# A change to a kernel

A Trainium2 kernel in Tile for eight cores. Each change is traced through the code before it is run; then its result is given, and at the end why.

## The inputs

From the reference program:

~~~python
kernel_name = 'mk_xattn_ffn_d1_seqx_r4_e438a9'
~~~

The reference program's inputs, by name, type and shape, before any split over the cores:

~~~text
x: bfloat16 [8, 512, 256]
ctx_1024: bfloat16 [8, 512, 256]
L0_xattn_Wq: bfloat16 [256, 256]
L0_xattn_bq: bfloat16 [256]
L0_xattn_Wk: bfloat16 [256, 256]
L0_xattn_bk: bfloat16 [256]
L0_xattn_Wv: bfloat16 [256, 256]
L0_xattn_bv: bfloat16 [256]
L0_xattn_gamma: bfloat16 [256]
L0_xattn_beta: bfloat16 [256]
L0_ffn_gate_w: bfloat16 [8, 256]
L0_ffn_expert_w: bfloat16 [8, 256, 256]
~~~

## The kernel

This version passes the check below.

~~~python
from concourse import bass, mybir
BF = mybir.dt.bfloat16
F32 = mybir.dt.float32
I32 = mybir.dt.int32
U32 = mybir.dt.uint32
ALU = mybir.AluOpType
AF = mybir.ActivationFunctionType
ET = mybir.EngineType
def input_shard_spec():
    sp = (("core_a", "core_b", "hbm"), None, None)
    return {"x": sp, "ctx_1024": sp}
def kernel(tc, ins, outs):
    nc = tc.nc
    with (
        tc.sbuf_pool(name="const", bufs=1) as cp,
        tc.sbuf_pool(name="work", bufs=2) as wp,
        tc.sbuf_pool(name="ptile", bufs=8) as pp,
        tc.psum_pool(name="psum", bufs=1) as sp,
        tc.manual_schedule(),
    ):
        _body(tc, nc, ins, outs[0], cp, wp, pp, sp)
def _body(tc, nc, ins, out, cp, wp, pp, sp):
    x, ctx = ins["x"], ins["ctx_1024"]
    x_sb = cp.tile([128, 4, 256], BF, name="x_sb")
    ctxT = cp.tile([128, 2, 512], BF, name="ctxT")
    wk = cp.tile([128, 2, 256], BF, name="wk")
    wq = cp.tile([128, 2, 256], BF, name="wq")
    wvT = cp.tile([128, 2, 256], BF, name="wvT")
    weT = cp.tile([128, 2, 2048], BF, name="weT")
    rows = cp.tile([1, 2, 16, 2, 16], BF, name="rows")
    bvb = cp.tile([128, 256], BF, name="bvb")
    wkD = cp.tile([128, 2, 16, 2, 16], BF, name="wkD")
    wqD = cp.tile([128, 2, 16, 2, 16], BF, name="wqD")
    gb = cp.tile([128, 2, 256], BF, name="gb")
    gw = cp.tile([8, 256], BF, name="gw")
    xr = x[0].rearrange("(c p) f -> p c f", p=128)
    nc.sync.dma_start(out=x_sb[:, 0, :], in_=xr[:, 0, :])
    nc.scalar.dma_start(out=wk[:], in_=ins["L0_xattn_Wk"][:, :].rearrange("(b p) i -> p b i", p=128))
    nc.sync.dma_start_transpose(out=ctxT[:], in_=ctx[0])
    nc.scalar.dma_start(out=wq[:], in_=ins["L0_xattn_Wq"][:, :].rearrange("(b p) i -> p b i", p=128))
    nc.scalar.dma_start(out=x_sb[:, 1, :], in_=xr[:, 1, :])
    nc.sync.dma_start_transpose(out=wvT[:], in_=ins["L0_xattn_Wv"][:, :])
    nc.sync.dma_start_transpose(out=weT[:], in_=ins["L0_ffn_expert_w"][:, :, :].rearrange("e f h -> (e f) h"))
    one1 = cp.tile([128, 128], BF, name="one1")
    onesm = cp.tile([128, 512], BF, name="onesm")
    ident = cp.tile([128, 128], BF, name="ident")
    negI = cp.tile([128, 128], BF, name="negI")
    iota8 = cp.tile([128, 8], F32, name="iota8")
    iotai = cp.tile([128, 8], I32, name="iotai")
    V = cp.tile([128, 4, 16, 32], BF, name="V")
    xb = cp.tile([128, 4, 256], BF, name="xb")
    st1 = cp.tile([128, 4, 6], F32, name="st1")
    mv1 = cp.tile([128, 4, 2], F32, name="mv1")
    rs1 = cp.tile([128, 4], F32, name="rs1")
    xn = cp.tile([128, 4, 256], BF, name="xn")
    KT = cp.tile([128, 4, 512], BF, name="KT")
    QT = cp.tile([128, 4, 512], BF, name="QT")
    xnT = cp.tile([128, 2, 512], BF, name="xnT")
    biasc = cp.tile([128, 8], F32, name="biasc")
    gT = cp.tile([128, 2, 8], BF, name="gT")
    warm = cp.tile([1, 1], F32, name="warm")
    mhalf = cp.tile([128, 4], F32, name="mhalf")
    chk = cp.tile([128, 4], F32, name="chk")
    okc = cp.tile([128, 4], F32, name="okc")
    o3 = cp.tile([128, 258], BF, name="o3")
    everys = [cp.tile([128, 8, 258 if c == 3 else 256], BF, name="ev%d" % c) for c in range(4)]
    ev3 = everys[3]
    okm = cp.tile([128, 1], BF, name="okm")
    flag = cp.tile([1, 1], I32, name="flag")
    nc.vector.memset(one1[:], 1.0)
    nc.vector.memset(onesm[:], 1.0)
    nc.vector.memset(mhalf[:], -0.5)
    nc.scalar.activation(out=warm[:], in_=one1[0:1, 0:1], func=AF.Exp)
    nc.gpsimd.dma_start(out=rows[:, 0], in_=ins["L0_xattn_bk"][:].rearrange("(h d) -> h d", d=16).unsqueeze(1).to_broadcast([16, 2, 16]).unsqueeze(0))
    nc.gpsimd.dma_start(out=rows[:, 1], in_=ins["L0_xattn_bq"][:].rearrange("(h d) -> h d", d=16).unsqueeze(1).to_broadcast([16, 2, 16]).unsqueeze(0))
    nc.gpsimd.affine_select(out=ident[:], in_=one1[:], compare_op=ALU.is_equal, fill=0.0, base=0, pattern=[[-1, 128]], channel_multiplier=1)
    nc.gpsimd.dma_start(out=x_sb[:, 2:4, :], in_=xr[:, 2:4, :])
    nc.gpsimd.dma_start(out=bvb[:], in_=ins["L0_xattn_bv"][:].unsqueeze(0).to_broadcast([128, 256]))
    nc.vector.memset(V[:].rearrange("p a b c -> p (a b c)").bitcast(U32), 0)
    def rstd(dst, var):
        nc.vector.tensor_scalar_add(dst, var, 1e-5)
        nc.gpsimd.tensor_tensor(out=dst, in0=dst, in1=mhalf[:, 0 : dst.shape[1]], op=ALU.pow)
    def ln1a(cs):
        for c in cs:
            nc.vector.bn_stats(st1[:, c, :], x_sb[:, c, :])
        for c in cs:
            nc.vector.bn_aggr(mv1[:, c, :], st1[:, c, :])
        lo, hi = cs[0], cs[-1] + 1
        rstd(rs1[:, lo:hi], mv1[:, lo:hi, 1])
    def ln1b(c):
        nc.vector.tensor_scalar(out=xn[:, c, :], in0=x_sb[:, c, :], scalar1=mv1[:, c, 0:1], scalar2=rs1[:, c : c + 1], op0=ALU.subtract, op1=ALU.mult)
    def wdup(ps, dst, src, h0, h1, eng):
        n = (h1 - h0) * 32
        b0 = h0 // 8
        for kb in range(2):
            nc.tensor.matmul(
                ps[:, kb * n : (kb + 1) * n],
                lhsT=src[:, b0, kb * 128 : (kb + 1) * 128],
                rhs=ident[:, 16 * (h0 - 8 * b0) : 16 * (h1 - 8 * b0)].rearrange("p (h d) -> p h d", d=16).unsqueeze(2).to_broadcast([128, h1 - h0, 2, 16]),
                start=True, stop=True, skip_group_check=True,
            )
        if eng is None:
            return
        sv = ps[:, 0 : 2 * n].rearrange("p (k m) -> p k m", k=2)
        dv = dst[:, :, h0:h1].rearrange("p k h j d -> p k (h j d)")
        if eng == "act":
            nc.scalar.activation(out=dv, in_=sv, func=AF.Copy)
        else:
            nc.vector.tensor_copy(dv, sv)
    def bank(i, shape=(128, 512), dt=F32):
        return sp.tile(list(shape), dt, name="b%d" % i, offset=2048 * i)
    def wdev(ps, dst, c):
        nc.vector.tensor_copy(dst[:, :, 4 * c : 4 * c + 4].rearrange("p k h j d -> p k (h j d)"), ps[:, 0:256].rearrange("p (k m) -> p k m", k=2))
    def dup(ap, c):
        return ap[:, 4 * c : 4 * c + 4].rearrange("p h j d -> p (h j d)")
    def dummy(k, n=512, ps=None):
        ps = ps or bank(6)
        for _ in range(k):
            nc.tensor.matmul(ps[:, 0:n], lhsT=onesm[:, 0:128], rhs=onesm[:, 0:n], start=True, stop=True, skip_group_check=True)
    def biases(bps):
        for i in range(2):
            for c in range(4):
                j = 4 * i + c
                nc.tensor.matmul(bps[:, j : j + 1], lhsT=dup(rows[:, i], c), rhs=onesm[0:1, 0:1], start=True, stop=True, skip_group_check=True)
        nc.vector.tensor_copy(biasc[:], bps[:, 0:8])
    def xtr(b, cs):
        n = len(cs) * 128
        ps = bank(b, [128, 2, 256], BF)
        for i, c in enumerate(cs):
            for kb in range(2):
                nc.tensor.transpose(ps[:, kb, i * 128 : (i + 1) * 128], xn[:, c, kb * 128 : (kb + 1) * 128], ident[:])
        nc.vector.tensor_copy(xnT[:, :, cs[0] * 128 : (cs[-1] + 1) * 128], ps[:, :, 0:n])
    pairs = [(0, (0, 1, 2, 3), qq) for qq in range(4)]
    pairs += [(c, (2 * kp, 2 * kp + 1), qh) for c in range(1, 4) for qh in range(2) for kp in range(2)]
    NP = len(pairs)
    def qk(t, S, hls):
        c, kcs, qq = t
        w = 512 // len(kcs)
        for kk, kc in enumerate(kcs):
            for hl in hls:
                o = (hl % 2) * 512 + kk * w
                dst = S[hl // 2][:, o : o + w]
                src = QT[32 * hl : 32 * hl + 32, c, :]
                if c:
                    dst = dst.rearrange("p (q r) -> p q r", r=32)
                    src = src.rearrange("p (r q) -> p q r", q=16)[:, 8 * qq : 8 * qq + 8, :]
                else:
                    src = src[:, qq * 128 : (qq + 1) * 128]
                nc.tensor.matmul(dst, lhsT=KT[32 * hl : 32 * hl + 32, c, kc * 128 : (kc + 1) * 128], rhs=src, start=True, stop=True, skip_group_check=True, tile_position=(32 * hl, 0))
    ring = [0]
    def stile(j=None):
        if j is None:
            j = ring[0] = (ring[0] + 1) % 3
        return sp.tile([128, 1024], F32, name="S%d" % j, offset=4096 * j)
    def ex(S):
        P = pp.tile([128, 1024], BF, name="P")
        nc.scalar.activation(out=P[:], in_=S[:], func=AF.Exp, scale=0.5, bias=-24.0)
        return P
    def pv(acc, P, t):
        c, kcs, qq = t
        w = 512 // len(kcs)
        for kk, kc in enumerate(kcs):
            for hl in range(4):
                o = (hl % 2) * 512 + kk * w
                nc.tensor.matmul(acc[32 * hl : 32 * hl + 32, qq * w : (qq + 1) * w], lhsT=V[:, kc, 4 * c + hl, :], rhs=P[hl // 2][:, o : o + w], start=kc == 0, stop=kc == 3, tile_position=(0, 32 * hl), skip_group_check=True)
    def state(c):
        d = dict(
            zt=wp.tile([128, 16, 32], F32, name="zt%d" % c),
            rec=wp.tile([128, 16], F32, name="rec%d" % c),
            y=wp.tile([128, 256], BF, name="y%d" % c),
            s1=wp.tile([128, 12], F32, name="s1%d" % c),
            m1=wp.tile([128, 2], F32, name="m1%d" % c),
            r1=wp.tile([128, 1], F32, name="r1%d" % c),
            t=wp.tile([128, 256], F32, name="t%d" % c),
            x2=wp.tile([128, 256], BF, name="x2%d" % c),
            s2=wp.tile([128, 6], F32, name="s2%d" % c),
            m2=wp.tile([128, 2], F32, name="m2%d" % c),
            r2=wp.tile([128, 1], F32, name="r2%d" % c),
            sc=wp.tile([128, 8], F32, name="sc%d" % c),
            mx=wp.tile([128, 8], F32, name="mx%d" % c),
            ix=wp.tile([128, 8], U32, name="ix%d" % c),
            oh=wp.tile([128, 8], F32 if c >= 2 else BF, name="oh%d" % c),
            xT=wp.tile([128, 2, 128], BF, name="xT%d" % c),
            o=wp.tile([128, 256], BF, name="o%d" % c),
            sm=wp.tile([128, 1], BF, name="sm%d" % c),
            nt=wp.tile([128, 256], BF, name="nt%d" % c),
            h=wp.tile([128, 256], BF, name="h%d" % c),
            xs=wp.tile([128, 256], F32, name="xs%d" % c),
            gj=wp.tile([128, 16], F32, name="gj%d" % c),
        )
        return d
    def z1(c, d, acc, h):
        zt, rec = d["zt"], d["rec"]
        q = slice(8 * h, 8 * h + 8)
        if c == 0:
            if h == 0:
                nc.vector.transpose(zt[:], acc[:].rearrange("p (r q) -> p q r", q=16))
        else:
            nc.vector.transpose(zt[:, q, :], acc[:, 256 * h : 256 * h + 256].rearrange("p (q r) -> p q r", r=32))
        nc.vector.reciprocal(rec[:, q], zt[:, q, 16])
    def z2(c, d, h, eng):
        zt, rec, y = d["zt"], d["rec"], d["y"]
        q = slice(8 * h, 8 * h + 8)
        f = slice(128 * h, 128 * h + 128)
        eng.tensor_tensor(out=zt[:, q, 0:16], in0=zt[:, q, 0:16], in1=rec[:, q].unsqueeze(2).to_broadcast([128, 8, 16]), op=ALU.mult)
        eng.tensor_tensor(out=y[:, f].rearrange("p (q d) -> p q d", d=16), in0=zt[:, q, 0:16], in1=xn[:, c, f].rearrange("p (q d) -> p q d", d=16), op=ALU.add)
    def z3(d, h):
        nc.vector.bn_stats(d["s1"][:, 6 * h : 6 * h + 6], d["y"][:, 128 * h : 128 * h + 128])
    def stat1(d):
        nc.vector.bn_aggr(d["m1"][:], d["s1"][:])
        rstd(d["r1"][:], d["m1"][:, 1:2])
    def guard(c, d):
        nc.vector.scalar_tensor_tensor(out=d["gj"][:], in0=d["zt"][:, :, 16], scalar=d["m1"][:, 1:2], in1=d["rec"][:], op0=ALU.add, op1=ALU.add, accum_out=chk[:, c : c + 1])
    def guard_row():
        nc.vector.tensor_scalar(out=okc[:], in0=chk[:], scalar1=1e30, scalar2=None, op0=ALU.is_le)
        with nc.allow_low_precision(reason="0 or 1"):
            nc.vector.tensor_reduce(out=o3[:, 256:258], in_=okc[:].unsqueeze(1).to_broadcast([128, 2, 4]), axis=mybir.AxisListType.X, op=ALU.min)
    def x2_pool(c, d):
        nc.vector.tensor_scalar(out=d["nt"][:], in0=d["y"][:], scalar1=d["m1"][:, 0:1], scalar2=d["r1"][:], op0=ALU.subtract, op1=ALU.mult)
        nc.gpsimd.tensor_tensor(out=d["t"][:], in0=d["nt"][:], in1=gb[:, 0, :], op=ALU.mult)
        nc.gpsimd.tensor_tensor(out=d["x2"][:], in0=d["t"][:], in1=xb[:, c, :], op=ALU.add)
    def x2_t(d):
        nc.vector.scalar_tensor_tensor(out=d["t"][:], in0=d["y"][:], scalar=d["m1"][:, 0:1], in1=gb[:, 0, :], op0=ALU.subtract, op1=ALU.mult)
    def x2_dve(c, d, acc_sum):
        with nc.allow_low_precision(reason="row sum feeds a bf16 matmul operand"):
            nc.vector.scalar_tensor_tensor(out=d["x2"][:], in0=d["t"][:], scalar=d["r1"][:], in1=xb[:, c, :], op0=ALU.mult, op1=ALU.add, accum_out=d["sm"][:] if acc_sum else None)
    def stat2(d):
        nc.vector.bn_stats(d["s2"][:], d["x2"][:])
        nc.vector.bn_aggr(d["m2"][:], d["s2"][:])
        rstd(d["r2"][:], d["m2"][:, 1:2])
    def hnorm(d):
        nc.vector.tensor_scalar(out=d["h"][:], in0=d["x2"][:], scalar1=d["m2"][:, 0:1], scalar2=d["r2"][:], op0=ALU.subtract, op1=ALU.mult)
        nc.gpsimd.tensor_tensor(out=d["xs"][:], in0=d["x2"][:], in1=d["h"][:], op=ALU.add)
    def htr(d, b=7):
        tp = bank(b, [128, 2, 128], BF)
        for kb in range(2):
            nc.tensor.transpose(tp[:, kb, :], d["h"][:, kb * 128 : (kb + 1) * 128], ident[:])
        nc.vector.tensor_copy(d["xT"][:], tp[:])
    def gate(d, gps):
        gate_mm(d, gps)
        gate_dve(d, gps)
    def gate_mm(d, gps):
        for kb in range(2):
            nc.tensor.matmul(gps, lhsT=d["xT"][:, kb, :], rhs=gT[:, kb, :], start=kb == 0, stop=kb == 1, skip_group_check=True)
    def gate_dve(d, gps):
        nc.vector.tensor_copy(d["sc"][:], gps)
        nc.vector.max(d["mx"][:], d["sc"][:])
        nc.vector.max_index(d["ix"][:], d["mx"][:], d["sc"][:])
        nc.vector.tensor_scalar(out=d["oh"][:], in0=iota8[:], scalar1=d["ix"][:, 0:1], scalar2=None, op0=ALU.is_equal)
    def ohb_mm(d, es):
        if 0 in es:
            d["ohb"] = bank(7, [128, 8, 128], BF)
            d["xm"] = wp.tile([128, 2, 8, 128], BF, name="xm")
        for e in es:
            nc.tensor.transpose(d["ohb"][:, e, :], d["oh"][:, e : e + 1].to_broadcast([128, 128]), ident[:])
    def ohb_tt(d, n):
        for kb in range(2):
            nc.vector.tensor_tensor(
                out=d["xm"][:, kb, 4 * n : 4 * n + 4, :],
                in0=d["ohb"][:, 4 * n : 4 * n + 4, :],
                in1=d["xT"][:, kb, :].unsqueeze(1).to_broadcast([128, 4, 128]),
                op=ALU.mult,
            )
    def experts_m(d, es, b=7):
        if 0 in es:
            d["sel"] = bank(b)[:, 0:256]
        for e in es:
            for kb in range(2):
                nc.tensor.matmul(d["sel"], lhsT=d["xm"][:, kb, e, :], rhs=weT[:, kb, e * 256 : (e + 1) * 256], start=e == 0 and kb == 0, stop=e == 7 and kb == 1, skip_group_check=True)
    def out_h(d):
        nc.vector.tensor_tensor(out=d["o"][:], in0=d["sel"], in1=d["xs"][:], op=ALU.add)
    def exp_mm(d, n, e_):
        for kb in range(2):
            nc.tensor.matmul(e_, lhsT=d["xT"][:, kb, :], rhs=weT[:, kb, n * 512 : (n + 1) * 512], start=kb == 0, stop=kb == 1, skip_group_check=True)
    def exp_sel(d, n, e_, eng):
        tmp = d["tmp%d" % n] = wp.tile([128, 2, 256], BF, name="tmp%d" % n)
        if eng == "act":
            for i in range(2):
                e = 2 * n + i
                nc.scalar.activation(out=tmp[:, i, :], in_=e_[:, i * 256 : (i + 1) * 256], func=AF.Copy, scale=d["oh"][:, e : e + 1])
        else:
            nc.vector.tensor_tensor(out=tmp[:], in0=e_.rearrange("p (e f) -> p e f", e=2), in1=d["oh"][:, 2 * n : 2 * n + 2].unsqueeze(2).to_broadcast([128, 2, 256]), op=ALU.mult)
    def exp_acc(d, n, sel, start, stop):
        for i in range(2):
            nc.tensor.matmul(sel, lhsT=ident[:], rhs=d["tmp%d" % n][:, i, :], start=start and i == 0, stop=stop and i == 1, skip_group_check=True)
    def send(c, o, eng):
        ev = everys[c]
        cc.remote_dma_broadcast_einops(ev[:], o[:], remote_sem=cc.sems[c], repeat="R p f -> S p R f")
        cc.wait_inc(cc.sems[c], 16, acquire=[ev[:]])
        eng.dma_start(out=out[:, c * 128 : (c + 1) * 128, :].rearrange("r p f -> p r f"), in_=ev[:, :, 0:256])
    def wd(ps, dst, src, c, eng="dve"):
        wdup(ps, dst, src, 4 * c, 4 * c + 4, eng)
    def mbank():
        return bank(7)
    def kmm(i, c, ps, o=0, n=512):
        w, src = ((wkD, ctxT), (wqD, xnT))[i]
        for kb in range(2):
            nc.tensor.matmul(ps[:, 0:n], lhsT=dup(w[:, kb], c), rhs=src[:, kb, o : o + n], start=kb == 0, stop=kb == 1, skip_group_check=True)
    def kev(i, c, ps, o=0, n=512, eng="dve"):
        dst = (KT, QT)[i][:, c, o : o + n]
        bias = biasc[:, 4 * i + c : 4 * i + c + 1]
        if eng == "act":
            nc.scalar.activation(out=dst, in_=ps[:, 0:n], func=AF.Identity, bias=bias, scale=1.0)
        else:
            nc.vector.tensor_scalar(out=dst, in0=ps[:, 0:n], scalar1=bias, scalar2=None, op0=ALU.add)
    def vmm(kc, ps):
        for kb in range(2):
            nc.tensor.matmul(ps, lhsT=ctxT[:, kb, kc * 128 : (kc + 1) * 128], rhs=wvT[:, kb, :], start=kb == 0, stop=kb == 1, skip_group_check=True)
    def vev(kc, ps):
        nc.vector.tensor_tensor(out=V[:, kc, :, 0:16], in0=ps.rearrange("p (h d) -> p h d", h=16), in1=bvb[:].rearrange("p (h d) -> p h d", h=16), op=ALU.add)
    dummy(4)
    ln1a([0])
    wps = bank(4)
    wd(wps, wkD, wk, 0, "act")
    dummy(2)
    ln1b(0)
    biases(bank(7))
    nc.vector.bn_stats(st1[:, 1, :], x_sb[:, 1, :])
    xtr(3, [0])
    wps = bank(5)
    wd(wps, wqD, wq, 0, "act")
    b0, b1, b2 = bank(0), bank(1), bank(2)
    kmm(0, 0, b0, 0, 256)
    kev(0, 0, b0, 0, 256, "act")
    nc.vector.bn_stats(st1[:, 2, :], x_sb[:, 2, :])
    nc.vector.bn_aggr(mv1[:, 1, :], st1[:, 1, :])
    rstd(rs1[:, 1:2], mv1[:, 1:2, 1])
    kmm(0, 0, b1, 256, 256)
    kmm(1, 0, b2, 0, 128)
    kev(1, 0, b2, 0, 128)
    kev(0, 0, b1, 256, 256, "act")
    ln1b(1)
    S = [stile(0), stile(1)]
    qk(pairs[0], S, (0, 1))
    qk(pairs[0], S, (2, 3))
    nc.gpsimd.dma_start(out=gb[:, 0, :], in_=ins["L0_xattn_gamma"][:].unsqueeze(0).to_broadcast([128, 256]))
    nc.vector.bn_stats(st1[:, 3, :], x_sb[:, 3, :])
    for c in (2, 3):
        nc.vector.bn_aggr(mv1[:, c, :], st1[:, c, :])
    xtr(4, [1])
    rstd(rs1[:, 2:4], mv1[:, 2:4, 1])
    b5 = bank(5)
    dummy(2, 512, b5)
    kmm(1, 0, b5, 128, 128)
    kev(1, 0, b5, 128, 128)
    nc.gpsimd.dma_start(out=gb[:, 1, :], in_=ins["L0_xattn_beta"][:].unsqueeze(0).to_broadcast([128, 256]))
    dummy(2, 512)
    ln1b(2)
    ln1b(3)
    nc.gpsimd.dma_start(out=gw[:], in_=ins["L0_ffn_gate_w"][:, :])
    nc.gpsimd.iota(iotai[:], [[1, 8]], base=0, channel_multiplier=0)
    cctx = tc.collective(replica_groups=[list(range(8))], shared_outs=[e[:] for e in everys], sems=4)
    cc = cctx.__enter__()
    T = {}
    D = {}
    accs = {}
    Ps = {}
    def do_pv(k):
        c = pairs[k][0]
        if c not in accs:
            accs[c] = bank(6)
        pv(accs[c], Ps[k], pairs[k])
    def slot(n):
        if n == 0:
            T["wk"] = bank(7)
            wd(T["wk"], wkD, wk, 1, None)
            T["wq"] = bank(4)
            wd(T["wq"], wqD, wq, 1, None)
        elif n == 1:
            xtr(6, [2, 3])
            wdev(T["wk"], wkD, 1)
            T["m"] = bank(5)
            kmm(1, 0, T["m"], 256, 256)
            kev(1, 0, T["m"], 256, 256)
        elif n == 2:
            wdev(T["wq"], wqD, 1)
            T["k"] = bank(6)
            kmm(0, 1, T["k"])
        elif n == 3:
            kev(0, 1, T["k"])
            T["q"] = bank(7)
            kmm(1, 1, T["q"])
        elif n == 4:
            kev(1, 1, T["q"])
            T["v0"] = bank(4)
            vmm(0, T["v0"][:, 0:256])
            vmm(1, T["v0"][:, 256:512])
        elif n == 5:
            vev(0, T["v0"][:, 0:256])
            vev(1, T["v0"][:, 256:512])
            T["v1"] = bank(7)
            vmm(2, T["v1"][:, 0:256])
            vmm(3, T["v1"][:, 256:512])
            nc.vector.memset(V[:, :, :, 16:17], 1.0)
        elif n == 6:
            vev(2, T["v1"][:, 0:256])
            vev(3, T["v1"][:, 256:512])
            for c in range(4):
                nc.gpsimd.tensor_tensor(out=xb[:, c, :], in0=x_sb[:, c, :], in1=gb[:, 1, :], op=ALU.add)
        elif n == 7:
            do_pv(0)
            T["m"] = bank(7)
            wd(T["m"], wkD, wk, 2)
            nc.vector.tensor_copy(iota8[:], iotai[:])
            nc.vector.tensor_scalar(out=negI[:], in0=ident[:], scalar1=-1.0 / 256.0, scalar2=None, op0=ALU.mult)
        elif n == 8:
            do_pv(1)
            do_pv(2)
            T["m"] = bank(7)
            wd(T["m"], wqD, wq, 2)
        elif n == 9:
            do_pv(3)
            T["m"] = bank(7)
            kmm(0, 2, T["m"])
            kev(0, 2, T["m"])
        elif n == 10:
            d = D[0] = state(0)
            z1(0, d, accs[0], 0)
            z1(0, d, accs[0], 1)
            T["m"] = bank(7)
            kmm(1, 2, T["m"])
            kev(1, 2, T["m"])
            z2(0, d, 0, nc.gpsimd)
            z2(0, d, 1, nc.gpsimd)
        elif n == 11:
            do_pv(4)
        elif n == 12:
            T["m"] = bank(7)
            wd(T["m"], wkD, wk, 3)
            do_pv(5)
            z3(D[0], 0)
            z3(D[0], 1)
            stat1(D[0])
        elif n == 13:
            D[1] = state(1)
            z1(1, D[1], accs[1], 0)
            T["m"] = bank(7)
            wd(T["m"], wqD, wq, 3)
            x2_pool(0, D[0])
            z2(1, D[1], 0, nc.gpsimd)
        elif n == 14:
            do_pv(6)
            T["m"] = bank(7)
            kmm(0, 3, T["m"])
            kev(0, 3, T["m"])
        elif n == 15:
            T["m"] = bank(7)
            kmm(1, 3, T["m"])
            kev(1, 3, T["m"])
            stat2(D[0])
            z3(D[1], 0)
        elif n == 16:
            do_pv(7)
            gps = bank(7)
            for b in range(2):
                nc.tensor.matmul(gps[:, b * 8 : b * 8 + 8], lhsT=gw[:, b * 128 : (b + 1) * 128], rhs=ident[0:8, 0:8], start=True, stop=True, skip_group_check=True)
            nc.vector.tensor_copy(gT[:], gps[:, 0:16].rearrange("p (b e) -> p b e", b=2))
            z1(1, D[1], accs[1], 1)
            hnorm(D[0])
            z2(1, D[1], 1, nc.gpsimd)
        elif n == 17:
            htr(D[0])
        elif n == 18:
            do_pv(8)
            gate(D[0], bank(7)[:, 0:8])
            z3(D[1], 1)
            stat1(D[1])
        elif n == 19:
            guard(0, D[0])
            x2_pool(1, D[1])
        elif n == 20:
            do_pv(9)
            ohb_mm(D[0], range(8))
            D[2] = state(2)
            z1(2, D[2], accs[2], 0)
            ohb_tt(D[0], 0)
            ohb_tt(D[0], 1)
            z2(2, D[2], 0, nc.gpsimd)
        elif n == 21:
            guard(1, D[1])
        elif n == 22:
            do_pv(10)
            stat2(D[1])
            experts_m(D[0], (0, 1))
        elif n == 23:
            experts_m(D[0], (2, 3))
            z3(D[2], 0)
        elif n == 24:
            do_pv(11)
            experts_m(D[0], (4, 5))
            hnorm(D[1])
        elif n == 25:
            experts_m(D[0], (6, 7))
            z1(2, D[2], accs[2], 1)
            z2(2, D[2], 1, nc.vector)
        elif n == 26:
            do_pv(12)
            out_h(D[0])
            send(0, D[0]["o"], nc.sync)
            z3(D[2], 1)
            stat1(D[2])
        elif n == 27:
            htr(D[1])
            x2_t(D[2])
        elif n == 28:
            do_pv(13)
            D[3] = state(3)
            z1(3, D[3], accs[3], 0)
            gate(D[1], bank(7)[:, 0:8])
            x2_dve(2, D[2], False)
            z2(3, D[3], 0, nc.gpsimd)
        elif n == 29:
            stat2(D[2])
            guard(2, D[2])
        elif n == 30:
            do_pv(14)
            ohb_mm(D[1], range(8))
            hnorm(D[2])
            ohb_tt(D[1], 0)
            ohb_tt(D[1], 1)
            z3(D[3], 0)
        elif n == 31:
            htr(D[2], 4)
    for k in range(NP):
        nS = None
        early_ = k < 3
        P0 = ex(S[0])
        if k + 1 < NP:
            if early_:
                nS = [stile(0), stile(1)]
            else:
                if k == 3:
                    ring[0] = 1
                nS = [stile(), stile()]
            qk(pairs[k + 1], nS, (0, 1) if early_ else (0, 1, 2, 3))
        slot(2 * k)
        P1 = ex(S[1])
        if early_:
            qk(pairs[k + 1], nS, (2, 3))
        Ps[k] = (P0, P1)
        S = nS
        slot(2 * k + 1)
    d2, d3 = D[2], D[3]
    do_pv(15)
    bank4 = bank(4)[:, 0:8]
    gate_mm(d2, bank4)
    z1(3, d3, accs[3], 1)
    z2(3, d3, 1, nc.vector)
    gate_dve(d2, bank4)
    z3(d3, 1)
    stat1(d3)
    x2_t(d3)
    guard(3, d3)
    guard_row()
    b2 = [bank(0), bank(1), bank(2), bank(3)]
    for n in range(4):
        exp_mm(d2, n, b2[n][:])
        exp_sel(d2, n, b2[n][:], "act")
    experts_m(D[1], range(4), 5)
    x2_dve(3, d3, True)
    sel2 = bank(4)
    m = mbank()
    for kb in range(2):
        sl = m[:, kb * 128 : (kb + 1) * 128]
        nc.tensor.matmul(sl, lhsT=d3["x2"][:, kb * 128 : (kb + 1) * 128], rhs=ident[:], start=True, stop=False, skip_group_check=True)
        nc.tensor.matmul(sl, lhsT=d3["sm"][:].to_broadcast([128, 128]), rhs=negI[:], start=False, stop=True, skip_group_check=True)
    nc.vector.tensor_copy(d3["xT"][:], m[:, 0:256].rearrange("p (k q) -> p k q", k=2))
    experts_m(D[1], range(4, 8), 5)
    gate(d3, bank(6)[:, 0:8])
    stat2(d3)
    out_h(D[1])
    send(1, D[1]["o"], nc.sync)
    for n in range(2):
        exp_acc(d2, n, sel2[:, 0:256], n == 0, n == 3)
    b3 = [bank(0), bank(1), bank(2), bank(3)]
    sel = bank(7)[:, 0:256]
    nc.tensor.matmul(sel, lhsT=ident[:], rhs=d3["x2"][:], start=True, stop=False, skip_group_check=True)
    exp_mm(d3, 0, b3[0][:])
    exp_mm(d3, 1, b3[1][:])
    for n in range(2, 4):
        exp_acc(d2, n, sel2[:, 0:256], n == 0, n == 3)
    d2["sel"] = sel2[:, 0:256]
    out_h(d2)
    send(2, d2["o"], nc.sync)
    exp_mm(d3, 2, b3[2][:])
    exp_mm(d3, 3, b3[3][:])
    for n in range(4):
        exp_sel(d3, n, b3[n][:], ("dve", "act")[n % 2])
    for n in range(4):
        exp_acc(d3, n, sel, False, n == 3)
    mr = wp.tile([128, 1], F32, name="mr")
    xq = wp.tile([128, 256], BF, name="xq")
    nc.vector.tensor_tensor(out=mr[:], in0=d3["m2"][:, 0:1], in1=d3["r2"][:], op=ALU.mult)
    nc.vector.tensor_scalar(out=xq[:], in0=d3["x2"][:], scalar1=mr[:], scalar2=None, op0=ALU.subtract)
    nc.vector.scalar_tensor_tensor(out=o3[:, 0:256], in0=sel, scalar=d3["r2"][:], in1=xq[:], op0=ALU.mult, op1=ALU.add)
    send(3, o3, nc.sync)
    cctx.__exit__(None, None, None)
    with nc.allow_low_precision(reason="0 or 1"):
        nc.vector.tensor_reduce(out=okm[:], in_=ev3[:, :, 256], axis=mybir.AxisListType.X, op=ALU.min)
    fps = bank(7)[0:1, 0:1]
    nc.tensor.matmul(fps, lhsT=okm[:], rhs=onesm[:, 0:1], start=True, stop=True, skip_group_check=True)
    nc.vector.tensor_scalar(out=flag[:], in0=fps, scalar1=127.5, scalar2=None, op0=ALU.is_lt)
    fv = nc.values_load(flag[:], min_val=0, max_val=1)
    QTf = QT[:].rearrange("p c q -> p (c q)")
    KTf = KT[:].rearrange("p c q -> p (c q)")
    xnf = xn[:].rearrange("p c f -> p (c f)")
    xbf = xb[:].rearrange("p c f -> p (c f)")
    def exact_chunk(c, V2, oall):
        Qc = wp.tile([128, 512], BF, name="e_q")
        Kc = wp.tile([128, 512], BF, name="e_k")
        Vc = wp.tile([128, 4, 128], BF, name="e_v")
        nc.gpsimd.tensor_copy(Qc[:], QTf[:, bass.ds(c * 512, 512)])
        nc.gpsimd.tensor_copy(Kc[:], KTf[:, bass.ds(c * 512, 512)])
        nc.gpsimd.tensor_copy(Vc[:], V2[:].rearrange("p k h d -> p k (h d)")[:, :, bass.ds(c * 128, 128)])
        acc = bank(6)
        for hl in range(4):
            g = slice(32 * hl, 32 * hl + 32)
            for qt in range(4):
                S = bank(qt % 2)
                nc.tensor.matmul(S[:], lhsT=Qc[g, qt * 128 : (qt + 1) * 128], rhs=Kc[g, :], start=True, stop=True, skip_group_check=True, tile_position=(32 * hl, 0))
                s_ok = wp.tile([128, 512], F32, name="e_ok")
                okn = wp.tile([128, 512], I32, name="e_okn")
                mxr = wp.tile([128, 1], F32, name="e_mx")
                P = wp.tile([128, 512], BF, name="e_p")
                PT = wp.tile([128, 4, 128], BF, name="e_pt")
                nc.gpsimd.memset(s_ok[:], float("-inf"))
                s_sb = wp.tile([128, 512], F32, name="e_s")
                nc.scalar.activation(out=s_sb[:], in_=S[:], func=AF.Copy)
                nc.vector.tensor_tensor(out=okn[:], in0=s_sb[:], in1=s_sb[:], op=ALU.is_equal)
                nc.vector.copy_predicated(s_ok[:], okn[:], s_sb[:])
                nc.vector.tensor_reduce(out=mxr[:], in_=s_ok[:], axis=mybir.AxisListType.X, op=ALU.max)
                nc.gpsimd.tensor_scalar(out=mxr[:], in0=mxr[:], scalar1=-0.5, scalar2=None, op0=ALU.mult)
                nc.scalar.activation(out=P[:], in_=s_ok[:], func=AF.Exp, bias=mxr[:], scale=0.5)
                tp = bank(2 + qt % 2, [128, 4, 128], BF)
                for kc in range(4):
                    nc.tensor.transpose(tp[:, kc, :], P[:, kc * 128 : (kc + 1) * 128], ident[:])
                nc.vector.tensor_copy(PT[:], tp[:])
                for kc in range(4):
                    nc.tensor.matmul(acc[g, qt * 128 : (qt + 1) * 128], lhsT=Vc[:, kc, g], rhs=PT[:, kc, :], start=kc == 0, stop=kc == 3, tile_position=(0, 32 * hl), skip_group_check=True)
        d = state(3)
        zt, rec, y = d["zt"], d["rec"], d["y"]
        za = wp.tile([128, 16, 16], F32, name="e_za")
        zb = wp.tile([128, 16, 16], F32, name="e_zb")
        zok = wp.tile([128, 16, 16], I32, name="e_zok")
        nc.vector.transpose(zt[:], acc[:].rearrange("p (r q) -> p q r", q=16))
        nc.vector.reciprocal(rec[:], zt[:, :, 16])
        nc.vector.tensor_tensor(out=za[:], in0=zt[:, :, 0:16], in1=rec[:].unsqueeze(2).to_broadcast([128, 16, 16]), op=ALU.mult)
        nc.vector.tensor_tensor(out=zok[:], in0=za[:], in1=za[:], op=ALU.is_equal)
        nc.gpsimd.memset(zb[:], 0.0)
        nc.vector.copy_predicated(zb[:], zok[:], za[:])
        nc.vector.tensor_tensor(out=y[:], in0=zb[:].rearrange("p q d -> p (q d)"), in1=xnf[:, bass.ds(c * 256, 256)], op=ALU.add)
        z3(d, 0)
        z3(d, 1)
        stat1(d)
        x2_t(d)
        nc.vector.scalar_tensor_tensor(out=d["x2"][:], in0=d["t"][:], scalar=d["r1"][:], in1=xbf[:, bass.ds(c * 256, 256)], op0=ALU.mult, op1=ALU.add)
        stat2(d)
        hnorm(d)
        htr(d)
        gate(d, bank(7)[:, 0:8])
        d["oh"] = wp.tile([128, 8], BF, name="e_oh")
        nc.vector.tensor_scalar(out=d["oh"][:], in0=iota8[:], scalar1=d["ix"][:, 0:1], scalar2=None, op0=ALU.is_equal)
        ohb_mm(d, range(8))
        ohb_tt(d, 0)
        ohb_tt(d, 1)
        experts_m(d, range(8))
        nc.vector.tensor_tensor(out=oall[:, bass.ds(c * 256, 256)], in0=d["sel"], in1=d["xs"][:], op=ALU.add)
    with tc.If(fv != 0, preferred_fallthrough_block=False):
        V2 = cp.tile([128, 4, 16, 32], BF, name="V2")
        vok = cp.tile([128, 4, 16, 32], mybir.dt.int16, name="vok")
        oall = cp.tile([128, 1024], BF, name="oall")
        eall = cp.tile([128, 8, 1024], BF, name="eall")
        nc.vector.tensor_tensor(out=vok[:], in0=V[:], in1=V[:], op=ALU.is_equal)
        nc.vector.memset(V2[:].rearrange("p a b c -> p (a b c)").bitcast(U32), 0)
        nc.vector.copy_predicated(V2[:], vok[:], V[:])
        with tc.For_i(0, 4, 1) as c:
            exact_chunk(c, V2, oall)
        with tc.collective(replica_groups=[list(range(8))], shared_outs=[eall[:]], sems=1) as cc:
            (recv,) = cc.sems
            cc.remote_dma_broadcast_einops(eall[:], oall[:], remote_sem=recv, repeat="R p f -> S p R f")
            cc.wait_inc(recv, 16, acquire=[eall[:]])
        for c in range(4):
            nc.sync.dma_start(out=out[:, c * 128 : (c + 1) * 128, :].rearrange("r p f -> p r f"), in_=eall[:, :, c * 256 : (c + 1) * 256])
~~~

## The check

Each version is built for the chip and then run in the instruction-level simulator with its race detector on. The run must end, and the outputs must be finite and agree with the reference within bounds. A version can fail by a data race, a semaphore race, a deadlock, NaN or inf, wrong values, a read of memory that it has not written, or a refusal by the build. The simulator fills memory that was never written with NaN and refuses most reads of bytes that still belong to an earlier tile. Tile gives a tile its slot at its first write; tiles of one tag take their slots in the order in which the code first writes them, while other ready work may be reordered; a deadlock over slots is found when the kernel is built. The race detector takes semaphore waits and drains, with what follows from them, as order. Queue order serves between TensorE's matmuls and transposes, except in the row-tile case below; on another engine it does not order a compute instruction's write after an earlier compute instruction's read, whatever the distance. It also counts as data races, when nothing orders them, two engines on one PSUM bank and 32-partition quadrant, reads included; two matmuls from different row tiles of one tiling mode into one bank and quadrant; and two Pool instructions in which different Q7 cores both read or both write the same 16 partitions, the cores being counted from each operand's start partition. A wait on an engine's compute instruction covers its earlier compute instructions. Most reads of SBUF or PSUM bytes last written under another tensor's name are refused, padding included.

## Change 1, to the kernel above

~~~diff
--- before.py
+++ after.py
@@ -224,6 +224,12 @@
     def x2_dve(c, d, acc_sum):
         with nc.allow_low_precision(reason="row sum feeds a bf16 matmul operand"):
             nc.vector.scalar_tensor_tensor(out=d["x2"][:], in0=d["t"][:], scalar=d["r1"][:], in1=xb[:, c, :], op0=ALU.mult, op1=ALU.add, accum_out=d["sm"][:] if acc_sum else None)
+    def stat2a(d):
+        nc.vector.bn_stats(d["s2"][:], d["x2"][:])
+    def stat2b(d):
+        nc.vector.bn_aggr(d["m2"][:], d["s2"][:])
+    def stat2c(d):
+        rstd(d["r2"][:], d["m2"][:, 1:2])
     def stat2(d):
         nc.vector.bn_stats(d["s2"][:], d["x2"][:])
         nc.vector.bn_aggr(d["m2"][:], d["s2"][:])
@@ -231,11 +237,13 @@
     def hnorm(d):
         nc.vector.tensor_scalar(out=d["h"][:], in0=d["x2"][:], scalar1=d["m2"][:, 0:1], scalar2=d["r2"][:], op0=ALU.subtract, op1=ALU.mult)
         nc.gpsimd.tensor_tensor(out=d["xs"][:], in0=d["x2"][:], in1=d["h"][:], op=ALU.add)
-    def htr(d, b=7):
+    def htr(d, b=7, ev=True):
         tp = bank(b, [128, 2, 128], BF)
         for kb in range(2):
             nc.tensor.transpose(tp[:, kb, :], d["h"][:, kb * 128 : (kb + 1) * 128], ident[:])
-        nc.vector.tensor_copy(d["xT"][:], tp[:])
+        d["tp"] = tp
+        if ev:
+            nc.vector.tensor_copy(d["xT"][:], tp[:])
     def gate(d, gps):
         gate_mm(d, gps)
         gate_dve(d, gps)
@@ -253,8 +261,8 @@
             d["xm"] = wp.tile([128, 2, 8, 128], BF, name="xm")
         for e in es:
             nc.tensor.transpose(d["ohb"][:, e, :], d["oh"][:, e : e + 1].to_broadcast([128, 128]), ident[:])
-    def ohb_tt(d, n):
-        for kb in range(2):
+    def ohb_tt(d, n, kbs=(0, 1)):
+        for kb in kbs:
             nc.vector.tensor_tensor(
                 out=d["xm"][:, kb, 4 * n : 4 * n + 4, :],
                 in0=d["ohb"][:, 4 * n : 4 * n + 4, :],
@@ -423,6 +431,10 @@
             z2(0, d, 0, nc.gpsimd)
             z2(0, d, 1, nc.gpsimd)
         elif n == 11:
+            gps = bank(7)
+            for b in range(2):
+                nc.tensor.matmul(gps[:, b * 8 : b * 8 + 8], lhsT=gw[:, b * 128 : (b + 1) * 128], rhs=ident[0:8, 0:8], start=True, stop=True, skip_group_check=True)
+            nc.vector.tensor_copy(gT[:], gps[:, 0:16].rearrange("p (b e) -> p b e", b=2))
             do_pv(4)
         elif n == 12:
             T["m"] = bank(7)
@@ -451,10 +463,7 @@
             z3(D[1], 0)
         elif n == 16:
             do_pv(7)
-            gps = bank(7)
-            for b in range(2):
-                nc.tensor.matmul(gps[:, b * 8 : b * 8 + 8], lhsT=gw[:, b * 128 : (b + 1) * 128], rhs=ident[0:8, 0:8], start=True, stop=True, skip_group_check=True)
-            nc.vector.tensor_copy(gT[:], gps[:, 0:16].rearrange("p (b e) -> p b e", b=2))
+            dummy(2, 512, bank(7))
             z1(1, D[1], accs[1], 1)
             hnorm(D[0])
             z2(1, D[1], 1, nc.gpsimd)
@@ -466,6 +475,7 @@
             z3(D[1], 1)
             stat1(D[1])
         elif n == 19:
+            dummy(1, 512, bank(7))
             guard(0, D[0])
             x2_pool(1, D[1])
         elif n == 20:
@@ -510,17 +520,18 @@
             x2_dve(2, D[2], False)
             z2(3, D[3], 0, nc.gpsimd)
         elif n == 29:
-            stat2(D[2])
-            guard(2, D[2])
+            ohb_mm(D[1], range(8))
+            stat2a(D[2])
+            ohb_tt(D[1], 0, (0,))
+            stat2b(D[2])
+            ohb_tt(D[1], 0, (1,))
+            stat2c(D[2])
         elif n == 30:
             do_pv(14)
-            ohb_mm(D[1], range(8))
-            hnorm(D[2])
-            ohb_tt(D[1], 0)
             ohb_tt(D[1], 1)
             z3(D[3], 0)
         elif n == 31:
-            htr(D[2], 4)
+            hnorm(D[2])
     for k in range(NP):
         nS = None
         early_ = k < 3
@@ -542,22 +553,27 @@
         slot(2 * k + 1)
     d2, d3 = D[2], D[3]
     do_pv(15)
+    z1(3, d3, accs[3], 1)
+    htr(d2, 4, False)
+    experts_m(D[1], range(8), 5)
+    z2(3, d3, 1, nc.vector)
+    z3(d3, 1)
+    stat1(d3)
+    nc.vector.tensor_copy(d2["xT"][:], d2["tp"][:])
+    x2_t(d3)
+    b2 = [bank(0), bank(1), bank(2), bank(3)]
     bank4 = bank(4)[:, 0:8]
     gate_mm(d2, bank4)
-    z1(3, d3, accs[3], 1)
-    z2(3, d3, 1, nc.vector)
+    x2_dve(3, d3, True)
     gate_dve(d2, bank4)
-    z3(d3, 1)
-    stat1(d3)
-    x2_t(d3)
+    guard(2, d2)
     guard(3, d3)
-    guard_row()
-    b2 = [bank(0), bank(1), bank(2), bank(3)]
+    out_h(D[1])
+    send(1, D[1]["o"], nc.sync)
     for n in range(4):
         exp_mm(d2, n, b2[n][:])
         exp_sel(d2, n, b2[n][:], "act")
-    experts_m(D[1], range(4), 5)
-    x2_dve(3, d3, True)
+    guard_row()
     sel2 = bank(4)
     m = mbank()
     for kb in range(2):
@@ -565,11 +581,8 @@
         nc.tensor.matmul(sl, lhsT=d3["x2"][:, kb * 128 : (kb + 1) * 128], rhs=ident[:], start=True, stop=False, skip_group_check=True)
         nc.tensor.matmul(sl, lhsT=d3["sm"][:].to_broadcast([128, 128]), rhs=negI[:], start=False, stop=True, skip_group_check=True)
     nc.vector.tensor_copy(d3["xT"][:], m[:, 0:256].rearrange("p (k q) -> p k q", k=2))
-    experts_m(D[1], range(4, 8), 5)
     gate(d3, bank(6)[:, 0:8])
     stat2(d3)
-    out_h(D[1])
-    send(1, D[1]["o"], nc.sync)
     for n in range(2):
         exp_acc(d2, n, sel2[:, 0:256], n == 0, n == 3)
     b3 = [bank(0), bank(1), bank(2), bank(3)]
~~~

### Trace

Step 1. Hunks in order.
- `stat2a/b/c`: the three lines of `stat2` as separate helpers, tiles s2, m2, r2.
- `htr(d, b=7, ev=True)`: stores `d["tp"]`, evacuates only if `ev`.
- `ohb_tt(..., kbs=(0, 1))`: either half of xm can be written alone.
- Slot 11: gains the gT build in bank 7, before `do_pv(4)`.
- Slot 16: loses the gT build, gains `dummy(2, 512, bank(7))`.
- Slot 19: gains `dummy(1, 512, bank(7))`.
- Slot 29: `ohb_mm(D[1])`, half of its `ohb_tt`, split stat2 of D[2]; `guard(2)` leaves.
- Slot 30: keeps only `ohb_tt(D[1], 1)`. Slot 31: `hnorm(D[2])` instead of `htr`.
- Tail: `z1(3)`, htr of d2 in bank 4, all D[1] experts in bank 5, later evacuation of tp; `x2_dve(3)`, both guards, `send(1)` and `guard_row` move.
- Tail end: the second experts call and the old `out_h`/`send(1)` go.

Step 2. Are gw and bank 7 ready in slot 11? gw is written by `nc.gpsimd.dma_start(out=gw[:], ...)` before the loop, and Tile derives the wait. ident comes from the `affine_select`. The prior holder of bank 7 is slot 10's `kmm(1, 2, T["m"])`, whose only reader, `kev(1, 2, T["m"])`, is in that slot. The two gT matmuls write columns 0-7 and 8-15; the copy reads exactly `gps[:, 0:16]`. Each has start=True, so the second clears the bits of the first but not its data, as the Trainium skill's PSUM page states, and neither accumulates further. Slot 12 makes a new bank(7) after the copy. The first reader of gT is `gate(D[0], ...)` in slot 18, later than both the old and the new place.

Step 3. Do the dummies damage live PSUM? Before slot 16 bank 7 belongs to slot 15's `kmm(1, 3)`, read by `kev(1, 3, T["m"])` there. The dummy writes 512 fp32, one bank, from initialised onesm. Nothing reads it. Slot 17's `htr(D[0])` takes a new tile, writes 2 x 128 bf16 and reads those same bytes. In slot 19 the prior holder is slot 18's `bank(7)[:, 0:8]`, read by `tensor_copy(d["sc"][:], gps)`; the next is ohb in slot 20, whose eight transposes fill 8 x 128 bf16 before `ohb_tt`. Between a dummy and the next writer both are on TensorE with full 128 rows, so queue order suffices and no row-tile pair arises.

Step 4. Slot 29, k=14. `ohb_mm(D[1], range(8))` needs oh of D[1], written in slot 28 by `gate(D[1], bank(7)[:, 0:8])`; its sc copy also ends that tile's life. xm is allocated under tag xm with two buffers: D[0]'s is the first, D[1]'s the second, so no wait on a later reader. The xm quarters: slot 29 writes (kb 0, e 0-3) and (kb 1, e 0-3); slot 30 writes e 4-7 for both kb. Is any block of xm missing when the experts read? 2 x 8 blocks are covered before the tail. ohb is last read in slot 30, and the next bank 7 tile is `m = mbank()` in the tail.

Step 5. The split statistics of D[2]: x2 comes from `x2_dve(2, D[2], False)` in slot 28. Slot 29 runs bn_stats, bn_aggr, rstd in order, with ohb_tt between them on other tiles. `hnorm(D[2])` in slot 31 reads m2 and r2 after `stat2c`. The Pool pow and the vector read of r2 are on two engines; Tile sees the r2 dependency. All Pool operands start at partition 0, so cores own matching partitions.

Step 6. Are banks 4 and 5 free for the tail? The ring: k=3 sets ring 1 and takes S2, S0; k=4 S1, S2; k=5 S0, S1; the period is three, so k=12 takes S2, S0, k=13 S1, S2, and k=14 S0, S1. Pair 14 therefore uses S1 and S2, and `P1 = ex(S[1])` of k=14 is the last read of S2. Pair 15 is in S0 and S1, read in k=15. Thus `htr(d2, 4, False)` writes bank 4 and `experts_m(D[1], range(8), 5)` bank 5 after S2's last reader in program order; banks 0-3 follow the two exps of k=15.

Step 7. Could the delayed evacuation close a cycle over bank 4? Sequence: tp transposes; experts in bank 5; z2, z3, stat1; `nc.vector.tensor_copy(d2["xT"][:], d2["tp"][:])`; only then `bank4 = bank(4)[:, 0:8]` and `gate_mm`, the first write of the new tile. tp's last access is in front of it. `sel2 = bank(4)` is first written by `exp_acc(d2, 0, ...)`, after `gate_dve(d2, bank4)` has read. No holder needs a later instruction.

Step 8. Order of data in the tail. `z1(3, d3, accs[3], 1)` follows `do_pv(15)`, which closes the kc=3 sums; `z2(3, d3, 1, nc.vector)` follows z1; z3 of half 0 was in slot 30, so `stat1(d3)` sees all 12 columns of s1. `x2_t(d3)` precedes `x2_dve(3, d3, True)`, and x2 and sm precede the matmuls into m. `gate_mm(d2, ...)` reads xT after the copy. The later `gate(d3, bank(6)[:, 0:8])` replaces accs[3] after z1's read.

Step 9. Experts of D[1]: one call, start at e=0 kb=0, stop at e=7 kb=1, the whole chain in one bank with no other group there. The removed `experts_m(D[1], range(4, 8), 5)` is included. `out_h(D[1])` reads sel and xs; xs was written by `hnorm(D[1])` in slot 24.

Step 10. The guards. Does guard_row see an unwritten chk column? Columns 0 and 1 are written in slots 19 and 21, 2 and 3 by `guard(2, d2)` and `guard(3, d3)`; `guard_row()` comes after them and before `send(3, o3, nc.sync)`. guard(2) reads zt column 16, rec and m1 of d2, none rewritten since; z2 touches only zt 0:16. Operands are fp32, as before.

Step 11. send(1) moves earlier but keeps the order 0, 1, 2, 3, each with its own `cc.sems[c]`. Every core issues its own broadcast before waiting, and nothing before it depends on a later send. The engine that `wait_inc` occupies is not printed; whichever it is, the peers' data need only earlier instructions, so no wait is circular.

Step 12. The exact path calls `htr(d)`, `ohb_tt(d, 0)` and `stat2(d)`, whose defaults retain the old behaviour; `d["tp"]` is only a Python reference. The added forms use engine and operand kinds already legal: transposes bf16 into bf16 PSUM, one PSUM input in each ohb_tt.

Step 13. No fault survives. The riskiest new access is the late read of `d2["tp"]` in bank 4; it is closed because `bank4 = bank(4)[:, 0:8]` is first written only after `nc.vector.tensor_copy(d2["xT"][:], d2["tp"][:])`. What risk is left lies in the unprinted collective ordering of the earlier send(1). The forecast is a pass.

Verdict before the run: it passes the check (chance of passing: 91 in 100).

### Result

The version passed the check.

## Why change 1 passed

A near version read memory that it had not written, or went out of bounds:

~~~text
concourse.bass_interp.WorkerFailure: Worker process crashed during simulation: 2 (exit code 1), 5 (exit code 1), 7 (exit code 1), 8 (exit code 1)
Worker 2 raised RuntimeError: Attempt to read data for sbuf tensor chk_146 (id: 37) accessed memory that's partially uninitialized
(The other workers' errors are in this exception's `raised`, and on stderr.)
~~~

From that version to this one:

~~~diff
--- before.py
+++ after.py
@@ -567,4 +567,5 @@
     x2_dve(3, d3, True)
     gate_dve(d2, bank4)
+    guard(2, d2)
     guard(3, d3)
     out_h(D[1])
~~~

The place most easily broken is column 2 of `chk`. `guard(c, d)` writes one column through `accum_out=chk[:, c : c + 1]`, while `guard_row()` reads all four with `in0=chk[:]`. The change removes `guard(2, D[2])` from slot 29, so another call has to write column 2 before `guard_row()`.

That call is `guard(2, d2)` in the tail, between `gate_dve(d2, bank4)` and `guard(3, d3)`. Columns 0 and 1 come from slots 19 and 21, column 3 from `guard(3, d3)`, and `guard_row()` follows the expert loop. The sources of column 2 are still good there: zt column 16, rec and m1 of chunk 2 have not been rewritten, since `z2` changes only `zt[:, q, 0:16]`.

The near version differs by that one line. Without it column 2 has no writer, and its run ended with `chk_146` "partially uninitialized", as three written columns of four would give. The message names the tensor but not the reader; the reader is likely `guard_row()`, the only printed reader of `chk`. The rule, that a version can fail by a read of memory that it has not written, is in the stated check, and the message shows such a read of `chk` refused.

Another move, the late copy of `d2["tp"]`, is kept right by standing before the first write through `bank4`.

On a chip. No chip run of this version is shown, and a pass in the simulator leaves that open.

The trace in hindsight. Step 10 decided it: it asked whether `guard_row` sees an unwritten `chk` column and closed that with `guard(2, d2)`. Step 13 named the `d2["tp"]` read as the riskiest instead.

Step 1 is false in "Slot 30: keeps only `ohb_tt(D[1], 1)`": the slot also keeps `do_pv(14)` and `z3(D[3], 0)`; step 8 uses that z3 correctly. Step 11 is false in "The engine that `wait_inc` occupies": by default the call executes nothing and holds no engine; later accesses to the `acquire` buffer wait. It rested on unprinted code, though its finding stands without it. The ring recount in step 6 holds.

The pass settles for the simulator the doubt over the earlier `send(1)`.

To carry over. When a call that writes one column of a shared tile is moved out of a slot, count the writers of every column before the reader that takes the whole tile.
